# Front block: moving the router-score evacuation of the value/router PSUM banks from DVE to ACT, with the router bias added later on DVE

A Trainium2 kernel in raw Bass, reviewed for correctness before it was run.

## The reference

~~~python
import numpy as np
import jax
import jax.numpy as jnp
def _softmax(x, axis=-1):
    return jax.nn.softmax(x, axis=axis)
def _gelu(x):
    return jax.nn.gelu(x, approximate=True)
def _silu(x):
    return jax.nn.silu(x)
def _sigmoid(x):
    return jax.nn.sigmoid(x)
def _layernorm(x, axis=-1, eps=1e-05):
    m = jnp.mean(x, axis=axis, keepdims=True)
    v = jnp.var(x, axis=axis, keepdims=True)
    return (x - m) / jnp.sqrt(v + eps)
def _scatter_add(tgt, idx, src, axis=0):
    return tgt.at[idx].add(src)
def _segment_sum(src, seg, n):
    return jax.ops.segment_sum(src, seg, n)
kernel_name = 'mk_recurrent_d1_jaxref_r4_06ed44'
def setup_inputs(seed: int=0):
    np.random.seed(seed)
    _w = jnp.asarray
    def _L0_attn_setup():
        import jax, jax.numpy as jnp
        import numpy as np
        import math
        B, Q, D = (2, 512, 256)
        H, R = (16, 12)
        DH = D // H
        RHO = 2.0
        MAX_OFFSET = 6.0
        def _split_heads(y):
            b, q, d = y.shape
            return y.reshape(b, q, H, DH).transpose(0, 2, 1, 3)
        def _sample(seq, pos):
            b, h, q, dh = seq.shape
            low = jnp.clip(jnp.floor(pos), 0, q - 1).astype(jnp.int32)
            high = jnp.clip(jnp.ceil(pos), 0, q - 1).astype(jnp.int32)
            frac = (pos - low.astype(pos.dtype))[..., None]
            bi = jnp.arange(b)[:, None, None, None]
            hi = jnp.arange(h)[None, :, None, None]
            gl = seq[bi, hi, low]
            gh = seq[bi, hi, high]
            return gl * (1.0 - frac) + gh * frac
        key = jax.random.key(seed)
        ks = jax.random.split(key, 16)
        s = 0.02
        inp = {'x': jax.random.normal(ks[0], (B, Q, D), dtype=jnp.float32), 'wq': jax.random.normal(ks[1], (D, D), dtype=jnp.float32) * s, 'bq': jnp.zeros((D,), jnp.float32), 'wk': jax.random.normal(ks[2], (D, D), dtype=jnp.float32) * s, 'bk': jnp.zeros((D,), jnp.float32), 'wv': jax.random.normal(ks[3], (D, D), dtype=jnp.float32) * s, 'bv': jnp.zeros((D,), jnp.float32), 'wo': jax.random.normal(ks[4], (D, D), dtype=jnp.float32) * s, 'bo': jnp.zeros((D,), jnp.float32), 'dw_w': jax.random.normal(ks[5], (D, 1, 3), dtype=jnp.float32) * s, 'dw_b': jnp.zeros((D,), jnp.float32), 'pw_w': jax.random.normal(ks[6], (H * R, D), dtype=jnp.float32) * s, 'pw_b': jnp.zeros((H * R,), jnp.float32), 'rel_scale': jnp.asarray(0.1, jnp.float32)}
        return inp
    _L0_attn_in = _L0_attn_setup()
    def _L0_ffn_setup():
        import jax, jax.numpy as jnp
        import numpy as np
        D, H, N, K = (256, 512, 8, 2)
        B, S = (4, 512)
        key = jax.random.key(seed)
        ks = jax.random.split(key, 4)
        x = jax.random.normal(ks[0], (B, S, D), dtype=jnp.float32)
        Wr = jax.random.normal(ks[1], (N, D), dtype=jnp.float32) / np.sqrt(D)
        br = jnp.zeros((N,), jnp.float32)
        Wl1 = jax.random.normal(ks[2], (N, D, 2 * H), dtype=jnp.float32) / np.sqrt(D)
        bl1 = jnp.zeros((N, 2 * H), jnp.float32)
        Wl2 = jax.random.normal(ks[3], (N, H, D), dtype=jnp.float32) / np.sqrt(H)
        bl2 = jnp.zeros((N, D), jnp.float32)
        biases_N = jnp.zeros((N,), jnp.float32)
        return {'x': x, 'Wr': Wr, 'br': br, 'Wl1': Wl1, 'bl1': bl1, 'Wl2': Wl2, 'bl2': bl2, 'biases_N': biases_N}
    _L0_ffn_in = _L0_ffn_setup()
    _d = {'L0_attn_x': _L0_attn_in['x'], 'L0_attn_wq': _L0_attn_in['wq'], 'L0_attn_bq': _L0_attn_in['bq'], 'L0_attn_wk': _L0_attn_in['wk'], 'L0_attn_bk': _L0_attn_in['bk'], 'L0_attn_wv': _L0_attn_in['wv'], 'L0_attn_bv': _L0_attn_in['bv'], 'L0_attn_wo': _L0_attn_in['wo'], 'L0_attn_bo': _L0_attn_in['bo'], 'L0_attn_dw_w': _L0_attn_in['dw_w'], 'L0_attn_dw_b': _L0_attn_in['dw_b'], 'L0_attn_pw_w': _L0_attn_in['pw_w'], 'L0_attn_pw_b': _L0_attn_in['pw_b'], 'L0_attn_rel_scale': _L0_attn_in['rel_scale'], 'L0_ffn_Wr': _L0_ffn_in['Wr'], 'L0_ffn_br': _L0_ffn_in['br'], 'L0_ffn_Wl1': _L0_ffn_in['Wl1'], 'L0_ffn_bl1': _L0_ffn_in['bl1'], 'L0_ffn_Wl2': _L0_ffn_in['Wl2'], 'L0_ffn_bl2': _L0_ffn_in['bl2'], 'L0_ffn_biases_N': _L0_ffn_in['biases_N']}
    _x0 = _d['L0_attn_x']
    _d['L0_attn_x'] = jax.random.normal(jax.random.fold_in(jax.random.key(seed), 1), (2, 4096, 256), dtype=_x0.dtype)
    del _x0
    return _d
def reference(L0_attn_x, L0_attn_wq, L0_attn_bq, L0_attn_wk, L0_attn_bk, L0_attn_wv, L0_attn_bv, L0_attn_wo, L0_attn_bo, L0_attn_dw_w, L0_attn_dw_b, L0_attn_pw_w, L0_attn_pw_b, L0_attn_rel_scale, L0_ffn_Wr, L0_ffn_br, L0_ffn_Wl1, L0_ffn_bl1, L0_ffn_Wl2, L0_ffn_bl2, L0_ffn_biases_N):
    def _L0_attn_ref(x, wq, bq, wk, bk, wv, bv, wo, bo, dw_w, dw_b, pw_w, pw_b, rel_scale):
        import jax, jax.numpy as jnp
        import numpy as np
        import math
        B, Q, D = (2, 512, 256)
        H, R = (16, 12)
        DH = D // H
        RHO = 2.0
        MAX_OFFSET = 6.0
        def _split_heads(y):
            b, q, d = y.shape
            return y.reshape(b, q, H, DH).transpose(0, 2, 1, 3)
        def _sample(seq, pos):
            b, h, q, dh = seq.shape
            low = jnp.clip(jnp.floor(pos), 0, q - 1).astype(jnp.int32)
            high = jnp.clip(jnp.ceil(pos), 0, q - 1).astype(jnp.int32)
            frac = (pos - low.astype(pos.dtype))[..., None]
            bi = jnp.arange(b)[:, None, None, None]
            hi = jnp.arange(h)[None, :, None, None]
            gl = seq[bi, hi, low]
            gh = seq[bi, hi, high]
            return gl * (1.0 - frac) + gh * frac
        b, q, d = x.shape
        q_lin = x @ wq.T + bq
        qh = _split_heads(q_lin)
        kh = _split_heads(x @ wk.T + bk)
        vh = _split_heads(x @ wv.T + bv)
        feat = q_lin.transpose(0, 2, 1)
        dw = jax.lax.conv_general_dilated(feat, dw_w, window_strides=(1,), padding=[(1, 1)], feature_group_count=D, dimension_numbers=('NCH', 'OIH', 'NCH'))
        dw = dw + dw_b[None, :, None]
        g = jax.nn.gelu(dw, approximate=False)
        off = jnp.einsum('od,bdq->boq', pw_w, g) + pw_b[None, :, None]
        off = off.transpose(0, 2, 1).reshape(b, q, H, R).transpose(0, 2, 1, 3)
        off = jnp.tanh(off) * MAX_OFFSET
        base = jnp.arange(q, dtype=x.dtype)[None, None, :, None]
        anchor = jnp.linspace(-RHO, RHO, R, dtype=x.dtype)[None, None, None, :]
        positions = jnp.clip(base + anchor + off, 0.0, q - 1.0)
        sk = _sample(kh, positions)
        sv = _sample(vh, positions)
        scores = jnp.einsum('bhqd,bhqrd->bhqr', qh, sk) / math.sqrt(DH)
        rel = positions - jnp.arange(q, dtype=x.dtype)[None, None, :, None]
        scores = scores - rel_scale * jnp.abs(rel)
        attn = jax.nn.softmax(scores, axis=-1)
        out = jnp.einsum('bhqr,bhqrd->bhqd', attn, sv)
        out = out.transpose(0, 2, 1, 3).reshape(b, q, d)
        return out @ wo.T + bo
    def _L0_ffn_ref(x, Wr, br, Wl1, bl1, Wl2, bl2, biases_N):
        import jax, jax.numpy as jnp
        import numpy as np
        D, H, N, K = (256, 512, 8, 2)
        B, S = (4, 512)
        Bb, Ss, Dd = x.shape
        scores_BSN = jnp.einsum('bsd,nd->bsn', x, Wr) + br
        w_BSN = jax.nn.softmax(scores_BSN, axis=-1)
        _, idx_BSK = jax.lax.top_k(scores_BSN + biases_N[None, None, :], K)
        val_BSK = jnp.take_along_axis(w_BSN, idx_BSK, axis=-1)
        val_BSK = val_BSK / jnp.sum(val_BSK, axis=-1, keepdims=True)
        M = Bb * Ss
        x_MD = x.reshape(M, Dd)
        idx_MK = idx_BSK.reshape(M, K)
        val_MK = val_BSK.reshape(M, K)
        h_NM2H = jnp.einsum('md,ndh->nmh', x_MD, Wl1) + bl1[:, None, :]
        a_NMH, b_NMH = (h_NM2H[..., :H], h_NM2H[..., H:])
        y_NMD = jnp.einsum('nmh,nhd->nmd', jax.nn.silu(a_NMH) * b_NMH, Wl2) + bl2[:, None, :]
        ew_MN = jnp.zeros((M, N), x.dtype)
        ew_MN = ew_MN.at[jnp.arange(M)[:, None], idx_MK].set(val_MK)
        y_MD = jnp.einsum('mn,nmd->md', ew_MN, y_NMD)
        return y_MD.reshape(Bb, Ss, Dd)
    x = L0_attn_x
    xn = _layernorm(x, axis=-1)
    s = _L0_attn_ref(xn, L0_attn_wq, L0_attn_bq, L0_attn_wk, L0_attn_bk, L0_attn_wv, L0_attn_bv, L0_attn_wo, L0_attn_bo, L0_attn_dw_w, L0_attn_dw_b, L0_attn_pw_w, L0_attn_pw_b, L0_attn_rel_scale)
    g = _silu(_L0_ffn_ref(xn, L0_ffn_Wr, L0_ffn_br, L0_ffn_Wl1, L0_ffn_bl1, L0_ffn_Wl2, L0_ffn_bl2, L0_ffn_biases_N))
    x = x + s * g
    return x
_drawn_inputs = setup_inputs
def setup_inputs(seed=0):
    import zlib
    import numpy as np
    out = dict(_drawn_inputs(seed))
    spreads = {'L0_attn_bq': (0.0, 0.8),
     'L0_attn_bk': (0.0, 0.8),
     'L0_attn_bv': (0.0, 0.8),
     'L0_attn_bo': (0.0, 0.342),
     'L0_attn_dw_b': (0.0, 0.8),
     'L0_attn_pw_b': (0.0, 0.8),
     'L0_ffn_br': (0.0, 0.8),
     'L0_ffn_bl1': (0.0, 0.8),
     'L0_ffn_bl2': (0.0, 0.8),
     'L0_ffn_biases_N': (0.0, 0.8)}
    factors = {'L0_attn_wq': 8.0,
     'L0_attn_wk': 8.0,
     'L0_attn_wv': 4.7,
     'L0_attn_wo': 3.979,
     'L0_attn_dw_w': 8.0,
     'L0_attn_pw_w': 8.0}
    for name, (base, spread) in spreads.items():
        noise = np.random.default_rng([zlib.crc32(name.encode()), seed]).standard_normal(out[name].shape)
        drawn = base * np.exp(spread * noise) if base else spread * noise
        out[name] = jnp.asarray(drawn.astype(out[name].dtype))
    for name, factor in factors.items():
        out[name] = (out[name] * factor).astype(out[name].dtype)
    return out
~~~

## The kernel before

This version failed with a data race:

~~~text
PsumBankConflict: PSUM bank conflict (core 0): DVE READ(pS) and the earlier Activation READ(pS) both use PSUM bank 0, partitions 0-31, and nothing orders them: the earlier instruction is Activation instruction #10 and engine DVE is only synchronized with Activation instructions through #8. Two engines may not access one 2048-byte PSUM bank within the same 32-partition quadrant at the same time, reads included and whether or not their bytes overlap (here partitions 0-127 on Activation and 0-127 on DVE): the bank is one single-ported RAM per partition and the hardware does not arbitrate. On trn2 the NEFF runs to completion and NRT reports TRAINIUM_NC_ERROR_TYPE_PSUM_COLLISION (NRT_EXEC_COMPLETED_WITH_ERR, code 1004), a colliding read can return corrupted data and a colliding Activation or DVE write is mostly dropped; measured for every pairing of a PE write, an Activation read or write and a DVE read or write in one block, clean across quadrants and across banks. Order the two with a semaphore wait, or put them on different banks. (neuron-cc's scheduler fences such pairs, in a pass concourse does not run; Tile serializes the accesses to each PSUM bank.)
Prior Instruction I-540 : ACT Activation wait:S[vr_done]>=1 out=[dt.float32@stage_set+4096:[[6144, 128], [1, 512]]] in=[dt.float32@pS_set:[[2048, 128], [512, 2], [1, 256]], 0, 1, 0] func=ActivationFunctionType.Identity  update:S[v_ready]++1
[cut]
~~~

Parts that the change does not touch are left out, as marked.

~~~python
from contextlib import ExitStack
import concourse.bass as bass
import numpy as np
from concourse import mybir
P = 128
F32 = mybir.dt.float32
BF16 = mybir.dt.bfloat16
I32 = mybir.dt.int32
U32 = mybir.dt.uint32
ACT = mybir.ActivationFunctionType
ALU = mybir.AluOpType
AX = mybir.AxisListType
ds = bass.ds
BATCH, SEQ, D = 2, 4096, 256
TOKENS = BATCH * SEQ
TILES = TOKENS // P
KC = D // P
HEADS, SAMPLES = 16, 12
DH = D // HEADS
HR = HEADS * SAMPLES
RHO, MAX_OFFSET = 2.0, 6.0
REACH = int(RHO + MAX_OFFSET)
LN_EPS = 1e-5
EXPERTS, HID, TOPK = 8, 512, 2
NB = 3
HC = HID // P
GROUP = 4
GTOK = GROUP * P
GROUPS_PER_SEQ = SEQ // GTOK
SLOT_PAIRS = TOKENS * TOPK // (2 * P) + EXPERTS
PAIR = 2 * P
SLOTS = SLOT_PAIRS * PAIR
LOW = P
HIGH = SLOTS // LOW
ONE_HOT = 8
CHUNKS = TOKENS * TOPK // (P * ONE_HOT)
COUNT_AT = 3
PLACE_AT = COUNT_AT + 2
YSLOTS = 8
FSLOTS = 5
STEPS = TILES // GROUP
TH = GROUP * HEADS
PAIRS = TH * SAMPLES
NJ = 2 * REACH + 1
KNOTS = 2 * REACH
SCALE = float(DH) ** -0.5
BATCHED = 4
HSLOTS = 4
LAG = 2
BLOCKS = 4
RB = SAMPLES // BLOCKS
BQ = BLOCKS * TH
BLOCK_KNOTS = KNOTS - BLOCKS
PARTS = BLOCK_KNOTS + 2
SUB = 32
SUBS = P // SUB
KEYS = SUB + 2 * REACH
BAND = HEADS * KEYS
ROWS = 2 * KEYS
HPAIRS = HEADS // 2
HALF = HPAIRS * DH
RG = P // (2 * DH)
SLOPES = P + 2 * REACH - 1
SKEYS = SUB + 2 * REACH - 1
S_ROW = SKEYS * HPAIRS
S_PITCH = S_ROW + HPAIRS
VROWS = TOKENS + P
LEAD = 12
STEP_PAIRS = 5
ROUND_STEPS = 4
ROUND_PAIRS = ROUND_STEPS * STEP_PAIRS
ROUNDS = (SLOT_PAIRS - LEAD) // ROUND_PAIRS
BESIDE = (SLOT_PAIRS - LEAD) // 2
BAND_SKEW = BAND - 1
# ... lines 75 to 94 left out
def front_block(nc, io, dram, keep):
    with ExitStack() as ctx:
        def sb(name, shape, dt=F32):
            return ctx.enter_context(nc.sbuf_tensor(name, shape, dt))
        def ps(name, shape, dt=F32):
            return ctx.enter_context(nc.psum_tensor(name, shape, dt))
        def sem(name):
            return ctx.enter_context(nc.semaphore(name))
        qT, kT, scores = keep["qT"], keep["kT"], keep["scores"]
        TE = [P, TILES, EXPERTS]
        TE_F = TILES * EXPERTS
        GROUP_F = GROUP * D
        LOW_F, HIGH_F = 2 * ONE_HOT * LOW, 2 * ONE_HOT * HIGH
# ... lines 108 to 113 left out
        SX_F = 2 * (SUBS // 2) * S_ROW
# ... lines 115 to 121 left out
        wvr = sb("wvr", [P, KC, D + EXPERTS])
        br_bc = sb("br_bc", [P, EXPERTS])
        bqk_col = sb("bqk_col", [P, 2 * KC])
        zeros = sb("zeros", [P, D])
# ... lines 126 to 173 left out
        qm = sb("qm", [P, 2, KC, 2 * SUBS, 2, SUB])
        pS = ps("pS", [P, RG, 512])
        pQK = ps("pQK", [P, KC, GTOK])
        pOff = ps("pOff", [P, 512])
        pInv = ps("pInv", [P, 512])
        pCount = pInv[:, HIGH:HIGH + 2 * EXPERTS]
        weights_in = sem("weights_in")
        bias_loaded = sem("bias_loaded")
        bias_zeroed = sem("bias_zeroed")
# ... lines 183 to 194 left out
        xnT_ready = sem("xnT_ready")
        vr_done = sem("vr_done")
        v_ready = sem("v_ready")
        r_ready = sem("r_ready")
        v_stored = [sem(f"v_stored{u}") for u in range(2)]
        ln_chain = sem("ln_chain")
# ... lines 201 to 225 left out
        TAIL = VROWS - TOKENS - REACH
        HALVES = SUBS // 2
        STORES = 16 * 2 * 2
        WEIGHTS = 16 * 5
        ROUTE_WEIGHTS = WEIGHTS + 16 * 5
        CONSTS = 9
# ... lines 232 to 242 left out
        def _(sp):
# ... lines 244 to 271 left out
            sp.wait_ge(bias_zeroed, 1)
            sp.dma_start(bias_in[0:1, D:], io["b_o"][None, :]).then_inc(bias_loaded, 16)
            for n in range(STEPS):
                store_xn(n)
# ... lines 276 to 279 left out
                if n == 1:
                    sp.dma_start(sel_bias[:], io["sel_bias"].partition_broadcast(P)).then_inc(weights_in, 16)
                    sp.dma_start(dw_w[:], io["dw_w"].rearrange("(k p) n -> p k n", p=P)).then_inc(weights_in, 16)
                    sp.dma_start(dw_b[:], io["dw_b"].rearrange("(k p) -> p k", p=P),
                                 allow_slow_non_contiguous=True).then_inc(weights_in, 16)
                    sp.dma_start(pw_w[:], io["pw_wT"].rearrange("(k p) n -> p k n", p=P)).then_inc(weights_in, 16)
                    sp.dma_start(pw_b[:], io["pw_b"].partition_broadcast(P)).then_inc(weights_in, 16)
            store_v(STEPS - 1)
            sp.wait_ge(bias_chain, 2 * NB - 1)
# ... lines 289 to 321 left out
            nc.gpsimd.iota(high_i[:], pattern=[[1, HIGH]], base=0, channel_multiplier=0).then_inc(consts, 1)
            nc.gpsimd.iota(token_i[:].rearrange("p (k t) -> p k t", k=TOPK), pattern=[[0, TOPK], [P, TILES]], base=0,
                           channel_multiplier=1).then_inc(consts, 1)
        @block.scalar
        def _(act):
            act.dma_start(wvr[:], io["w_vrT"].rearrange("(k p) n -> p k n", p=P)).then_inc(weights_in, 16)
            act.dma_start(wqk[:, :, 0:D], io["w_qkT"].rearrange("(k p) n -> p k n", p=P)[:, :, 0:D]).then_inc(weights_in, 16)
            act.dma_start(wqk[:, :, D:], io["w_qkT"].rearrange("(k p) n -> p k n", p=P)[:, :, D:]).then_inc(weights_in, 16)
            act.dma_start(br_bc[:], io["b_r"].partition_broadcast(P)).then_inc(weights_in, 16)
            act.dma_start(bqk_col[:], io["b_qk"].rearrange("(k p) -> p k", p=P),
                          allow_slow_non_contiguous=True).then_inc(weights_in, 16)
            def root(n):
                act.wait_ge(var_ready, n + 1)
                nc.scalar.activation(std[:], var[:], ACT.Sqrt).then_inc(std_ready, 1)
            def evacuate_x(n):
                act.wait_ge(xT_done, n + 1)
                nc.scalar.activation(qT[:, :, qcol(n):qcol(n) + GTOK], pQK[:], ACT.Identity).then_inc(xnT_ready, 1)
            def evacuate_v(n):
                if n >= 2:
                    act.wait_ge(v_stored[n % 2], 16 * (n // 2))
                for b in range(2):
                    act.wait_ge(vr_done, 2 * n + b + 1)
                    nc.scalar.activation(v[:, n % 2, 2 * b:2 * b + 2], pS[:, 2 * b:2 * b + 2, 0:D],
                                         ACT.Identity).then_inc(v_ready, 1)
            def evacuate_k(m):
                for c in range(KC):
                    act.wait_ge(qk_done, 2 * KC * m + c + 1)
                    nc.scalar.activation(kT[:, c, kcol(m):kcol(m) + GTOK], pQK[:, c], ACT.Identity,
                                         bias=bqk_col[:, KC + c:KC + c + 1]).then_inc(qk_ready, 1)
            def evacuate_q(m):
                act.wait_ge(qk_done, 2 * KC * (m + 1))
                for c in range(KC):
                    nc.scalar.activation(qT[:, c, qcol(m):qcol(m) + GTOK], pQK[:, c], ACT.Identity,
                                         bias=bqk_col[:, c:c + 1]).then_inc(qk_ready, 1)
            def mask_q(n, h):
                act.wait_ge(qk_ready, 2 * KC * (n + 1))
                if n > 0:
                    act.wait_ge(s_done, (n - 1) * GROUP + 2 * h + 2)
                col = qcol(n) + h * 2 * P
                for f in range(2):
                    nc.scalar.activation(qm[:, h, :, :, f], qT[:, :, col:col + 2 * P].rearrange("p c (s r) -> p c s r", r=SUB),
                                         ACT.Identity, scale=head_mask[:, f:f + 1]).then_inc(qm_ready, 1)
            def evacuate_s(n, a):
                N = n * GROUP + a
                act.wait_ge(s_done, N + 1)
                if N == 0:
                    for u in range(2):
                        act.wait_ge(v_stored[u], 16 * (STEPS // 2))
                if N >= 2:
                    act.wait_ge(sx_stored[a % 2], STORES * (N // 2))
                for s in range(HALVES):
                    ins = nc.scalar.activation(
                        Sx[:, a % 2, s].rearrange("p (k c g) -> p k c g", c=KC, g=RG),
                        pS[:, :, 0:KC * HALVES * SKEYS].rearrange("p g (c s k) -> p s k c g", c=KC, s=HALVES)[:, s],
                        ACT.Identity)
                ins.then_inc(s_ready, 1)
            def gelu(n):
                act.wait_ge(conv_done, n + 1)
                nc.scalar.activation(conv[:, n % 2], conv[:, n % 2], ACT.Gelu).then_inc(gel_ready, 1)
            def bases(n):
                if n >= 2:
                    act.wait_ge(pos_stored[n % 2], 16 * (n // 2))
                for a in range(GROUP):
                    ins = nc.scalar.activation(pos[:, n % 2, a], anchor[:].rearrange("p h r -> p (h r)"), ACT.Identity,
                                               bias=base_of(n, a))
                ins.then_inc(base_ready, 1)
# ... lines 388 to 392 left out
            for n in range(STEPS):
# ... lines 394 to 396 left out
                evacuate_v(n)
            act.wait_ge(weights_in, ROUTE_WEIGHTS)
            act.wait_ge(mask_set, 1)
            for m in range(2):
# ... lines 401 to 427 left out
        def _(pe):
# ... lines 429 to 437 left out
            def values(n):
                pe.wait_ge(xnT_ready, n + 1)
                if n > 0:
                    pe.wait_ge(r_ready, n)
                for b in range(2):
                    if n > 0:
                        pe.wait_ge(v_ready, 2 * (n - 1) + b + 1)
                    for a in range(2 * b, 2 * b + 2):
                        for c in range(KC):
                            mm = nc.tensor.matmul(pS[:, a, 0:D + EXPERTS], qT[:, c, qcol(n) + a * P:qcol(n) + (a + 1) * P],
                                                  wvr[:, c], start=(c == 0), stop=(c == KC - 1))
                    mm.then_inc(vr_done, 1)
            def project(m, o):
                for c in range(KC):
# ... lines 452 to 460 left out
            def head_scores(n, a):
                N = n * GROUP + a
                pe.wait_ge(qm_ready, (2 * n + a // 2 + 1) * 2)
                pe.wait_ge(k_sloped, min(n + 2, STEPS))
                if N == 0:
                    pe.wait_ge(v_ready, 2 * STEPS)
                    pe.wait_ge(r_ready, STEPS)
                else:
                    pe.wait_ge(s_ready, N)
                for c in range(KC):
                    for s in range(SUBS):
                        col = (c * HALVES + s // 2) * SKEYS
                        key = kcol(n) - REACH + a * P + s * SUB
                        for g in range(RG):
                            rows = slice(2 * DH * g, 2 * DH * (g + 1))
                            mm = nc.tensor.matmul(pS[s % 2 * 2 * SUB:(s % 2 + 1) * 2 * SUB, g, col:col + SKEYS],
                                                  qm[rows, a // 2, c, a % 2 * SUBS + s].rearrange("p f r -> p (f r)"),
                                                  kT[rows, c, key:key + SKEYS], start=True, stop=True)
# ... lines 479 to 502 left out
            transposes(0)
            pe.wait_ge(weights_in, WEIGHTS)
            for n in range(STEPS):
                if n + 1 < STEPS:
                    transposes(n + 1)
                values(n)
            for m in range(2):
                project(m, 0)
                project(m, 1)
            pe.wait_ge(weights_in, ROUTE_WEIGHTS)
            for n in range(STEPS):
                head_scores(n, 0)
# ... lines 515 to 532 left out
        def _(dve):
            V = nc.vector
            def per_expert(ap):
                return ap.unsqueeze(2).broadcast_to(TE)
            def per_tile(ap):
                return ap[:, None, :].broadcast_to(TE)
            CHAIN = 7
            def layernorm(n):
                u = n % 2
                chain = Chain(dve, ln_chain, n * CHAIN)
                dve.wait_ge(x_loaded[u], 16 * (n // 2) + 16)
                if n >= 2:
                    dve.wait_ge(xn_stored[u], 16 * (n // 2))
                    dve.wait_ge(xT_done, n - 1)
                for a in range(GROUP):
                    ins = V.bn_stats(stats[:, a], x_in[:, u, a])
                chain(ins)
                for a in range(GROUP):
                    ins = V.bn_aggr(mv[:, a], stats[:, a])
                chain(ins)
                V.tensor_scalar(var[:], mv[:, :, 1], LN_EPS, None, ALU.add).then_inc(var_ready, 1)
                dve.wait_ge(std_ready, n + 1)
                chain(V.reciprocal(rstd[:], std[:]))
                chain(V.tensor_tensor(std[:], rstd[:], rstd[:], ALU.mult))
                chain(V.tensor_tensor(std[:], std[:], var[:], ALU.mult))
                chain(V.tensor_scalar(std[:], std[:], -0.5, 1.5, ALU.mult, ALU.add))
                chain(V.tensor_tensor(rstd[:], rstd[:], std[:], ALU.mult))
                for a in range(GROUP):
                    ins = V.tensor_scalar(xn[:, u, a], x_in[:, u, a], mv[:, a, 0:1], rstd[:, a:a + 1],
                                          ALU.subtract, ALU.mult)
                ins.then_inc(xn_ready, 1)
            def router_scores(n):
                dve.wait_ge(vr_done, 2 * n + 2)
                V.tensor_tensor(scores[:, n * GROUP:(n + 1) * GROUP, :], pS[:, :, D:D + EXPERTS],
                                br_bc[:, None, :].broadcast_to([P, GROUP, EXPERTS]), ALU.add).then_inc(r_ready, 1)
            def slopes_of_k(m):
                dve.wait_ge(qk_ready, 2 * KC * m + KC)
                V.tensor_tensor(kT[:, :, kcol(m) - 1:kcol(m) - 1 + GTOK], kT[:, :, kcol(m):kcol(m) + GTOK],
                                kT[:, :, kcol(m) - 1:kcol(m) - 1 + GTOK], ALU.subtract).then_inc(k_sloped, 1)
            def convolve(n):
                dve.wait_ge(qk_ready, 2 * KC * min(n + 2, STEPS))
                if n >= 2:
                    dve.wait_ge(off_done, 2 * (n - 2) + 2)
                cc = Chain(dve, conv_chain, n * 2)
                u, col = n % 2, qcol(n)
                for c in range(KC):
                    ins = V.tensor_scalar(conv[:, u, c], qT[:, c, col:col + GTOK], dw_w[:, c, 1:2], dw_b[:, c:c + 1],
                                          ALU.mult, ALU.add)
                cc(ins)
                for c in range(KC):
                    ins = V.scalar_tensor_tensor(conv[:, u, c], qT[:, c, col - 1:col - 1 + GTOK], dw_w[:, c, 0:1],
                                                 conv[:, u, c], ALU.mult, ALU.add)
                cc(ins)
                for c in range(KC):
                    ins = V.scalar_tensor_tensor(conv[:, u, c], qT[:, c, col + 1:col + 1 + GTOK], dw_w[:, c, 2:3],
                                                 conv[:, u, c], ALU.mult, ALU.add)
                ins.then_inc(conv_done, 1)
            def offset_bias(n, h):
                dve.wait_ge(off_done, 2 * n + h + 1)
                V.tensor_tensor(off[:, n % 2, 2 * h:2 * h + 2], pOff[:, 0:2 * HR].rearrange("p (a c) -> p a c", a=2),
                                pw_b[:, None, :].broadcast_to([P, 2, HR]), ALU.add).then_inc(off_ready, 1)
            POS_CHAIN = 2
            def positions(n):
                u = n % 2
                pc = Chain(dve, pos_chain, n * POS_CHAIN)
                dve.wait_ge(tanh_ready, n + 1)
                dve.wait_ge(base_ready, n + 1)
                pc(V.scalar_tensor_tensor(pos[:, u], off[:, u], MAX_OFFSET, pos[:, u], ALU.mult, ALU.add))
                pc(V.tensor_scalar(pos[:, u], pos[:, u], 0.0, float(SEQ - 1), ALU.max, ALU.min))
                for a in range(GROUP):
                    ins = V.tensor_scalar(pos[:, u, a], pos[:, u, a], base_of(n, a), None, ALU.subtract)
                ins.then_inc(pos_ready, 1)
            chain = Chain(dve, route_chain)
            def shift_scores():
                chain(V.tensor_reduce(top[:], scores[:], AX.X, ALU.max))
                V.tensor_tensor(prod, scores[:], per_expert(top[:]), ALU.subtract).then_inc(exp_in, 1)
                chain(V.tensor_tensor(biased, scores[:], per_tile(sel_bias[:]), ALU.add))
            def choose(k):
                if k == 0:
                    for u in range(2):
                        dve.wait_ge(xn_stored[u], 16 * (STEPS // 2))
                    dve.wait_ge(xT_done, STEPS)
                chain(V.tensor_reduce(top[:], biased, AX.X, ALU.max))
                chain(V.tensor_tensor(is_top, biased, per_expert(top[:]), ALU.is_equal))
                chain(V.tensor_tensor(is_top, is_top, per_tile(e_first[:]), ALU.mult))
                chain(V.tensor_reduce(top[:], is_top, AX.X, ALU.max))
                chain(V.tensor_tensor(chosen[k], per_tile(e_first[:]), per_expert(top[:]), ALU.is_equal))
                if k == 0:
                    chain(V.scalar_tensor_tensor(biased.rearrange("p t e -> p (t e)"),
                                                 chosen[0].rearrange("p t e -> p (t e)"), -3.0e38,
                                                 biased.rearrange("p t e -> p (t e)"), ALU.mult, ALU.add))
            def gate_values():
                dve.wait_ge(exp_out, 1)
                for k in range(TOPK):
                    chain(V.tensor_tensor(prod, expw, chosen[k], ALU.mult))
                    chain(V.tensor_reduce(picked[:, k], prod, AX.X, ALU.add))
                chain(V.tensor_tensor(top[:], picked[:, 0], picked[:, 1], ALU.add))
                chain(V.reciprocal(top[:], top[:]))
                for k in range(TOPK):
# ... lines 632 to 639 left out
            def find_slots():
                dve.wait_ge(prefix_ready, 1)
                chain(V.tensor_scalar(rows_i[:], pCount[:, EXPERTS:2 * EXPERTS], float(PAIR - 1), None, ALU.add))
                shift = PAIR.bit_length() - 1
                chain(V.tensor_scalar(rows_i[:], rows_i[:], shift, shift, ALU.logical_shift_right, ALU.logical_shift_left))
# ... lines 645 to 647 left out
                chain(V.tensor_tensor(start[:], start[:], pCount[:, 0:EXPERTS], ALU.add))
                chain(V.tensor_tensor(rank, rank, per_tile(start[:]), ALU.add))
                for k in range(TOPK):
                    chain(V.tensor_tensor(prod, rank, chosen[k], ALU.mult))
# ... lines 652 to 654 left out
                shift = LOW.bit_length() - 1
                chain(V.tensor_scalar(high_part[:], slot_i[:], shift, None, ALU.logical_shift_right))
                V.tensor_copy(slot_high[:], high_part[:].rearrange("p k t -> p (k t)"))
                chain(V.tensor_scalar(slot_i[:], slot_i[:], LOW - 1, None, ALU.bitwise_and))
                chain(V.tensor_copy(slot_low[:], slot_i[:].rearrange("p k t -> p (k t)")))
            def experts_of_pairs():
                chain(V.tensor_scalar(tile_exp[:], tile_row[:], ends[0:1, 0:1], None, ALU.is_ge))
                for e in range(1, EXPERTS - 1):
                    chain(V.scalar_tensor_tensor(tile_exp[:], tile_row[:], ends[0:1, e:e + 1], tile_exp[:],
                                                 ALU.is_ge, ALU.add))
                V.tensor_copy(keep["tile_exp"][:], tile_exp[:])
            def place(m):
# ... lines 667 to 670 left out
                if m >= 2:
                    dve.wait_ge(placed, m - 1)
                V.tensor_tensor(is_low[:, k], low_row[:, None, :].broadcast_to([P, ONE_HOT, LOW]),
                                slot_low[:, c:c + ONE_HOT].unsqueeze(2).broadcast_to([P, ONE_HOT, LOW]), ALU.is_equal)
                for i in range(ONE_HOT):
                    ins = V.tensor_scalar(at_high[:, k, i], high_row[:], slot_high[:, c + i:c + i + 1],
                                          token[:, c + i:c + i + 1], ALU.is_equal, ALU.mult)
                ins.then_inc(one_hot, 1)
            V.memset(bias_in[:, D:], 0.0).then_inc(bias_zeroed, 1)
            layernorm(0)
            for b in range(BATCH):
                for col in (b * (SEQ + 2), b * (SEQ + 2) + SEQ + 1):
                    V.memset(qT[:, :, col:col + 1], 0.0)
            for col, n in ((0, REACH), (REACH + SEQ, 1), (REACH + SEQ + 1 + SEQ, REACH)):
                V.memset(kT[:, :, col:col + n], 0.0)
            for r, a in enumerate(anchors()):
                V.memset(anchor[:, :, r:r + 1], a)
            V.memset(zero_te[:], 0.0)
            layernorm(1)
            dve.wait_ge(bias_loaded, 32)
            parts = Chain(dve, bias_chain)
            for k in range(NB):
                parts(V.tensor_copy(bias_part[:, k], bias_in))
                if k < NB - 1:
                    parts(V.tensor_tensor(bias_in, bias_in, bias_part[:, k], ALU.subtract))
            dve.wait_ge(weights_in, WEIGHTS)
            router_scores(0)
            for n in range(2, STEPS):
                layernorm(n)
                router_scores(n - 1)
            dve.wait_ge(consts, CONSTS)
            chain(V.tensor_scalar(head_i[:], head_i[:], DH.bit_length() - 1, 1, ALU.logical_shift_right, ALU.bitwise_and))
            chain(V.tensor_copy(head_f[:], head_i[:]))
            for f in range(2):
                ins = V.tensor_scalar(head_mask[:, f:f + 1], head_f[:], float(f), None, ALU.is_equal)
            ins.then_inc(mask_set, 1)
            V.tensor_copy(e_first[:], rows_i[:])
            V.tensor_copy(tile_row[:], keep["tile_exp"][:])
            V.tensor_copy(low_row[:], low_i[:])
            V.tensor_copy(high_row[:], high_i[:])
            V.tensor_copy(token[:], token_i[:])
            chain(V.tensor_copy(base[:], base_i[:]))
            router_scores(STEPS - 1)
            dve.wait_ge(weights_in, ROUTE_WEIGHTS)
            dve.wait_ge(r_ready, STEPS)
            shift_scores()
            slopes_of_k(0)
            slopes_of_k(1)
            for n in range(STEPS):
                if n >= 2:
                    positions(n - 2)
                convolve(n)
                if n == 0:
                    choose(0)
                if n == 1:
                    choose(1)
                if n + 2 < STEPS:
                    slopes_of_k(n + 2)
                if n > 0:
                    offset_bias(n - 1, 0)
                if n == 2:
                    gate_values()
                if n == COUNT_AT:
                    count_rows()
                if n == COUNT_AT + 1:
                    find_slots()
                for m in chunks_of(n)[:1]:
                    place(m)
                if n > 0:
# ... lines 740 to 750 left out
def mix_block(nc, io, dram, keep):
    with ExitStack() as ctx:
        def sb(name, shape, dt=F32):
            return ctx.enter_context(nc.sbuf_tensor(name, shape, dt))
        def ps(name, shape, dt=F32):
            return ctx.enter_context(nc.psum_tensor(name, shape, dt))
        def sem(name):
            return ctx.enter_context(nc.semaphore(name))
        W2_F, W1_F, HID_F = HC * EXPERTS * D, 2 * KC * 2 * HID, HSLOTS * HC * PAIR
        ACT_F, ROW_F = 2 * HC * PAIR, 2 * 2 * D
        MOE_F = TILES * D
# ... lines 762 to 797 left out
        G = gslope[:, :, 1:KNOTS + 1]
# ... lines 799 to 876 left out
        LAST = STEPS - 1
        BATCHES = KNOTS // BATCHED
        CHAIN = 5 + 7 + 2 * BATCHES + 2
        FIRST_GATES = 10
        PREPARE_AFTER = (2, 8)
        EXPONENT_AFTER = (3, 10)
        END = BESIDE + 2
        END_STORED = END - 3
# ... lines 885 to 960 left out
        def _(pool):
            def load_xs(n, u):
                for s in range(2):
                    nc.gpsimd.indirect_dma_start(
                        out=xs[:, u, s], out_offset=None, in_=dram["xn"],
                        in_offset=bass.IndirectOffsetOnAxis(ap=keep["inv"][:, 2 * n + s:2 * n + s + 1], axis=0)).then_inc(
                            xs_loaded[u], 16)
# ... lines 968 to 1041 left out
            for c in range(TILES):
# ... lines 1043 to 1045 left out
                for k in range(TOPK):
                    nc.gpsimd.indirect_dma_start(
                        out=yk[:, c % YSLOTS, k], out_offset=None, in_=dram["ys"],
                        in_offset=bass.IndirectOffsetOnAxis(ap=keep["slot"][:, k, c:c + 1], axis=0)).then_inc(
                            y_loaded[c % YSLOTS], 16)
# ... lines 1051 to 1058 left out
        def _(act):
            def evacuate_x(n):
                act.wait_ge(xsT_done, n + 1)
                nc.scalar.activation(xsT[:], pX[:], ACT.Identity).then_inc(xsT_ready, 1)
            def silu(n, u, pair):
                act.wait_ge(b1_loaded[u], 16 * pair + 16)
# ... lines 1065 to 1070 left out
            def evacuate_b(n, h, u):
# ... lines 1072 to 1074 left out
                for c in range(HC):
                    ins = nc.scalar.activation(hid[:, h, c], pB[:, c], ACT.Identity, bias=b1[:, u, HC + c:HC + c + 1])
                ins.then_inc(b_ready, 1)
            def evacuate_y(n, u, pair):
                act.wait_ge(y_done, n + 1)
                if not (isinstance(n, int) and n < 2):
                    act.wait_ge(ys_stored[u], 16 * pair)
                nc.scalar.activation(ys[:, u], pY[:], ACT.Identity).then_inc(ys_ready, 1)
            def evacuate_band(t, c):
                act.wait_ge(bt_done, t * KC + c + 1)
                act.wait_ge(pv_done, t * KC + c + 1)
                nc.scalar.activation(bandT[0:ROWS, c * SUBS:(c + 1) * SUBS], pBT[0:ROWS], ACT.Identity).then_inc(bt_ready, 1)
            def evacuate_out(t):
                act.wait_ge(pv_done, KC * t + 2 * KC)
                for c in range(KC):
                    ins = nc.scalar.activation(outT[:, c], pO[:, 0, c * P:(c + 1) * P], ACT.Identity, bias=bv[:, c:c + 1])
                ins.then_inc(outT_ready, 1)
            def evacuate_proj(t, u, half_t):
# ... lines 1093 to 1095 left out
                elif not (isinstance(t, int) and t < 2):
                    act.wait_ge(pj_stored[u], 16 * half_t)
                nc.scalar.activation(pj[:, u], pO[:, 1], ACT.Identity).then_inc(pj_ready, 1)
            def by_block(ap):
                return ap.rearrange("p (b t r) -> p t b r", b=BLOCKS, r=RB)
            def by_token(ap):
                return ap.rearrange("p (t b r) -> p t b r", b=BLOCKS, r=RB)
            def prepare(it):
# ... lines 1104 to 1106 left out
                for b in range(BLOCKS):
                    ins = nc.scalar.activation(posT[:, b].rearrange("p (t r) -> p t r", r=RB), by_token(posn[:])[:, :, b],
                                               ACT.Identity, bias=shift[:, b:b + 1])
                ins.then_inc(posT_ready, 1)
                act.wait_ge(s_loaded, 16 * 2 * it + 16 * 2)
                for dst, first in ((base, 0), (last4, KNOTS - BLOCKS)):
                    nc.scalar.activation(dst[:].rearrange("p b (g h) -> p g b h", h=HPAIRS), slope[:, :, first:first + BLOCKS],
                                         ACT.Identity)
                nc.scalar.activation(tail4[:, BLOCKS - 1].rearrange("p (g h) -> p g h", h=HPAIRS), slope[:, :, KNOTS - 1],
                                     ACT.Identity).then_inc(ends_taken, 1)
                dist = parts[:, PARTS - 1]
                nc.scalar.activation(by_block(dist), by_token(posn[:]), ACT.Abs).then_inc(dist_set, 1)
                act.wait_ge(dist_set, it + 1)
                nc.scalar.activation(dist, dist, ACT.Identity, scale=rel_neg[:, 0:1]).then_inc(dist_ready, 1)
            def exponent(it):
                act.wait_ge(shift_ready, it + 1)
                if not (isinstance(it, int) and it == 0):
                    act.wait_ge(w_ready, it)
                nc.scalar.activation(by_token(prob[:]), by_block(score[:]), ACT.Exp, scale=SCALE).then_inc(prob_ready, 1)
            def period(n, h, pair, t=None, before=None):
                u = h % 2
                if t is not None:
                    evacuate_band(t, 0)
                    if before is not None:
                        evacuate_proj(*before)
                    evacuate_band(t, 1)
# ... lines 1133 to 1135 left out
                if not (isinstance(n, int) and n >= SLOT_PAIRS - 1):
                    evacuate_x(n + 1)
                if t is not None:
                    evacuate_out(t)
                if not (isinstance(n, int) and (n < LAG or n >= SLOT_PAIRS + LAG)):
# ... lines 1141 to 1154 left out
            def round_of(i):
                for j in range(ROUND_PAIRS):
# ... lines 1157 to 1162 left out
                    if isinstance(i, int) and t == 0:
                        before = None
                    if j % 2:
                        period(n, j % HSLOTS, pair)
# ... lines 1167 to 1175 left out
            def scale_y(c):
                act.wait_ge(y_loaded[c % YSLOTS], 16 * TOPK * (c // YSLOTS + 1))
                nc.scalar.activation(moe[:, c], yk[:, c % YSLOTS, 0], ACT.Identity, scale=keep["gate"][:, 0, c:c + 1]).then_inc(
                    y_scaled, 1)
            def gate_rows(g):
# ... lines 1181 to 1205 left out
        def _(pe):
# ... lines 1207 to 1259 left out
            def open_w2(n, u, pair):
                pe.wait_ge(b2_loaded[u], 16 * pair + 16)
                pe.wait_ge(hid_ready, n + 1)
                if not (isinstance(n, int) and n == 0):
                    pe.wait_ge(ys_ready, n)
            def period(n, h, pair, t=None, f=0, half_t=None, after=True):
                u = h % 2
                lagging = not (isinstance(n, int) and (n < LAG or n >= SLOT_PAIRS + LAG))
                whole = not (isinstance(n, int) and n >= SLOT_PAIRS)
                if whole:
# ... lines 1270 to 1273 left out
                    times_w1(pA, u, 0, range(0, 2))
                if t is not None:
                    transpose_band(t, f, half_t, 0)
                if whole:
                    times_w1(pA, u, 0, range(2, 4)).then_inc(a_done, 1)
                if lagging:
                    e = expert(n - LAG)
                if t is not None and after:
                    project(t - 1)
                if whole:
                    if not (isinstance(n, int) and n == 0):
                        pe.wait_ge(b_ready, n)
                    times_w1(pB, u, 1, range(0, 2))
                if t is not None:
                    transpose_band(t, f, half_t, 1)
                if whole:
                    times_w1(pB, u, 1, range(2, 4)).then_inc(b_done, 1)
                if whole and not (isinstance(n, int) and n == SLOT_PAIRS - 1):
                    transpose_x(n + 1, 1 - u, pair + u)
                if t is not None:
                    times_v(t, f, half_t, 0)
                if lagging:
                    open_w2(n - LAG, u, pair - 1)
                    times_w2(e, (h - LAG) % HSLOTS, u, 0)
                if t is not None:
                    times_v(t, f, half_t, 1)
                if lagging:
# ... lines 1301 to 1326 left out
        def _(dve):
            V = nc.vector
# ... lines 1329 to 1335 left out
            dve.wait_ge(rel_in, 16)
            V.tensor_scalar(rel_neg[:], rel[:], -1.0 / SCALE, None, ALU.mult).then_inc(rel_set, 1)
            def gate_hidden(n, h):
                dve.wait_ge(a_ready, n + 1)
# ... lines 1340 to 1343 left out
            def each_sample(ap):
                return ap.unsqueeze(2).broadcast_to([P, TH, SAMPLES])
            def bends(it):
                dve.wait_ge(s_loaded, 16 * 2 * it + 16 * 2)
# ... lines 1348 to 1354 left out
            def each_in_block(ap):
                return ap.unsqueeze(2).broadcast_to([P, BQ, RB])
            def products(it, some):
                if 0 in some:
# ... lines 1359 to 1365 left out
                return ins
            def scores(it, chain, also=None):
                dve.wait_ge(ends_taken, it + 1)
                V.tensor_tensor(in_block(parts[:, BLOCK_KNOTS]), in_block(posT[:].rearrange("p b q -> p (b q)")),
# ... lines 1370 to 1455 left out
            PLACES = ("products", "scores", "weights 0", "weights 2", "end")
# ... lines 1457 to 1487 left out
def build(nc, io):
    dram = {
        "xn": nc.dram_tensor("xn_rows", [TOKENS, D], F32).ap(),
        "S": nc.dram_tensor("S_rows", [2, TOKENS, S_PITCH], F32).ap(),
        "v": nc.dram_tensor("v_rows", [VROWS, D], F32).ap(),
        "pos": nc.dram_tensor("pos_rows", [TOKENS, HR], F32).ap(),
        "ys": nc.dram_tensor("ys_slots", [SLOTS, D], F32).ap(),
        "bias": nc.dram_tensor("bias_parts", [NB, EXPERTS, 2 * D], BF16).ap(),
        "band": nc.dram_tensor("band_rows", [TOKENS, BAND], F32).ap(),
        "proj": nc.dram_tensor("proj_rows", [TOKENS, D], F32).ap(),
    }
    with ExitStack() as ctx:
        def sb(name, shape, dt=F32):
            return ctx.enter_context(nc.sbuf_tensor(name, shape, dt))
# ... lines 1502 to 1508 left out
        with nc.sbuf_tensor("scores", [P, TILES, EXPERTS], F32) as scores, \
                nc.sbuf_tensor("qT", [P, KC, BATCH * (SEQ + 2)], F32) as qT, \
                nc.sbuf_tensor("kT", [P, KC, TOKENS + 1 + 2 * REACH], F32) as kT:
# ... lines 1512 to 1514 left out
def kernel(**inputs):
# ... lines 1516 to 1543 left out
    io = {k: nc.dram_tensor(f"in_{k}", v.shape, F32, kind="ExternalInput").ap() for k, v in arrays.items()}
    io["out"] = nc.dram_tensor("out", (TOKENS, D), F32, kind="ExternalOutput").ap()
# ... lines 1546 to 1549 left out
~~~

## The change

The value projection and the router logits share the four banks of `pS`, and two engines were emptying them at once. The change gives every read of `pS` to the Activation engine: after the two value copies of a step, one more `activation` copies the eight router columns of all four banks into `scores` and raises `r_ready`. The router bias `br_bc` is no longer added per step. DVE adds it once, over the whole `scores` tensor, at the head of `shift_scores`.

~~~diff
--- before.py
+++ after.py
@@ -342,8 +342,10 @@
                 for b in range(2):
                     act.wait_ge(vr_done, 2 * n + b + 1)
                     nc.scalar.activation(v[:, n % 2, 2 * b:2 * b + 2], pS[:, 2 * b:2 * b + 2, 0:D],
                                          ACT.Identity).then_inc(v_ready, 1)
+                nc.scalar.activation(scores[:, n * GROUP:(n + 1) * GROUP, :], pS[:, :, D:D + EXPERTS],
+                                     ACT.Identity).then_inc(r_ready, 1)
             def evacuate_k(m):
                 for c in range(KC):
                     act.wait_ge(qk_done, 2 * KC * m + c + 1)
                     nc.scalar.activation(kT[:, c, kcol(m):kcol(m) + GTOK], pQK[:, c], ACT.Identity,
@@ -560,12 +562,8 @@
                 for a in range(GROUP):
                     ins = V.tensor_scalar(xn[:, u, a], x_in[:, u, a], mv[:, a, 0:1], rstd[:, a:a + 1],
                                           ALU.subtract, ALU.mult)
                 ins.then_inc(xn_ready, 1)
-            def router_scores(n):
-                dve.wait_ge(vr_done, 2 * n + 2)
-                V.tensor_tensor(scores[:, n * GROUP:(n + 1) * GROUP, :], pS[:, :, D:D + EXPERTS],
-                                br_bc[:, None, :].broadcast_to([P, GROUP, EXPERTS]), ALU.add).then_inc(r_ready, 1)
             def slopes_of_k(m):
                 dve.wait_ge(qk_ready, 2 * KC * m + KC)
                 V.tensor_tensor(kT[:, :, kcol(m) - 1:kcol(m) - 1 + GTOK], kT[:, :, kcol(m):kcol(m) + GTOK],
                                 kT[:, :, kcol(m) - 1:kcol(m) - 1 + GTOK], ALU.subtract).then_inc(k_sloped, 1)
@@ -603,8 +601,10 @@
                     ins = V.tensor_scalar(pos[:, u, a], pos[:, u, a], base_of(n, a), None, ALU.subtract)
                 ins.then_inc(pos_ready, 1)
             chain = Chain(dve, route_chain)
             def shift_scores():
+                dve.wait_ge(r_ready, STEPS)
+                chain(V.tensor_tensor(scores[:], scores[:], per_tile(br_bc[:]), ALU.add))
                 chain(V.tensor_reduce(top[:], scores[:], AX.X, ALU.max))
                 V.tensor_tensor(prod, scores[:], per_expert(top[:]), ALU.subtract).then_inc(exp_in, 1)
                 chain(V.tensor_tensor(biased, scores[:], per_tile(sel_bias[:]), ALU.add))
             def choose(k):
@@ -692,13 +692,10 @@
             for k in range(NB):
                 parts(V.tensor_copy(bias_part[:, k], bias_in))
                 if k < NB - 1:
                     parts(V.tensor_tensor(bias_in, bias_in, bias_part[:, k], ALU.subtract))
-            dve.wait_ge(weights_in, WEIGHTS)
-            router_scores(0)
             for n in range(2, STEPS):
                 layernorm(n)
-                router_scores(n - 1)
             dve.wait_ge(consts, CONSTS)
             chain(V.tensor_scalar(head_i[:], head_i[:], DH.bit_length() - 1, 1, ALU.logical_shift_right, ALU.bitwise_and))
             chain(V.tensor_copy(head_f[:], head_i[:]))
             for f in range(2):
@@ -709,11 +706,9 @@
             V.tensor_copy(low_row[:], low_i[:])
             V.tensor_copy(high_row[:], high_i[:])
             V.tensor_copy(token[:], token_i[:])
             chain(V.tensor_copy(base[:], base_i[:]))
-            router_scores(STEPS - 1)
             dve.wait_ge(weights_in, ROUTE_WEIGHTS)
-            dve.wait_ge(r_ready, STEPS)
             shift_scores()
             slopes_of_k(0)
             slopes_of_k(1)
             for n in range(STEPS):
~~~

## The check

The check is the build for the chip, then a run in the instruction-level simulator with its race detector on. The run must end, and the outputs must be finite and agree with the reference within bounds. The ways it can end:

A. it passes
B. a data race: two accesses to the same memory (SBUF, PSUM or DRAM) that nothing orders, a PSUM bank conflict among them
C. a semaphore race: a wait that different increments can meet, or an increment or clear that is not ordered with a wait and can change what the wait sees
D. deadlock or hang: instructions wait on each other for ever, whether the build finds the cycle, the simulator stops, or the run times out
E. NaN or inf turns up in an output or on the way
F. wrong values: finite, but they differ from the reference by more than the check allows
G. a read of memory that was never written or still holds another tile's data, or an access out of bounds
H. the build refuses the kernel: no space, an operand or instruction that the hardware rules do not allow, or a check of the builder such as low-precision accumulation
I. the chip stops the program with an error

## The review, before the run

**The conflict on `pS`.** In the visible front block, DVE no longer reads `pS`. `evacuate_v`, the new copy and `evacuate_s` are all ACT instructions, so no two reading engines meet. DVE's remaining visible PSUM reads are `pOff` and `pCount` (in `pInv`), which are different banks.

**PE writes against the new ACT read.**
- The copy reads banks 0-3, columns 256:264. The `b = 1` pass has already waited `vr_done >= 2n+2`, so all four banks of step n are complete.
- PE reuses them in `values(n+1)` only after `pe.wait_ge(r_ready, n)` with n advanced by one, that is n+1 increments. The copy raises the n+1st.
- `head_scores(0, 0)` waits `v_ready >= 32` and `r_ready >= 16`. With STEPS = 16, ACT gives exactly 32 and 16.

**`scores`.** ACT writes tiles 4n to 4n+3, and 16 trips fill all 64. DVE reads them after `dve.wait_ge(r_ready, STEPS)`. The in-place add is chained before the first `tensor_reduce`, so same-engine read-after-write is covered. All three old `router_scores` calls and the definition are gone.

**`br_bc`.** The removed `WEIGHTS` wait is replaced by `dve.wait_ge(weights_in, ROUTE_WEIGHTS)` ahead of `shift_scores`. That is 160, all ten loads, so no partial count can satisfy it. The DVE code between the old and new positions reads constants under `consts`, not weights.

**Ordering lost with the DVE increments.** PE used to learn DVE progress through `r_ready`.
- `head_scores` still waits `k_sloped`, raised by DVE after the `base` copy and the halo memsets. ACT learns it in turn through `s_done`.
- `anchor` and `head_mask` reach ACT through `mask_set`.
- DVE's reuse of `xn` has its own `xT_done` and `xn_stored` waits and never needed `vr_done`.

**Deadlock.**
- The new ACT instruction needs only `vr_done`, which the preceding copy already required.
- DVE loses a wait in each trip.
- ACT's post-loop `mask_set` wait is met before DVE blocks on `r_ready`. The `ROUTE_WEIGHTS` loads are issued at `n == 1`.
- No new cycle appears.

**Chain counts.** `route_chain` gains one step. `Chain(dve, route_chain)` is called in program order, so its waits shift together. A literal count on `route_chain` in an omitted line would break, but the visible cross-engine handoffs use separate semaphores such as `exp_in`, `exp_out` and `prefix_ready`.

**Shapes and legality.** `RG` = 4 = `GROUP`, so the input is [128, 4, 8] with a 512-element step and the output is [128, 4, 8] contiguous, both fp32. The value copy already reads two banks in one instruction, and the Trainium skill's advanced-details page says trn2 allows one instruction to read several PSUM banks. `per_tile(br_bc[:])` has the same form as `per_tile(sel_bias[:])`. No buffer is added.

**Uninitialised reads.** The matmuls write columns 0:264 of each bank with `start` on the first of two K chunks, so 256:264 is defined.

**Numerics.** An fp32 Identity copy followed by the fp32 add gives the same sum as the fused read. Top-two choice, gates and the softmax shift all come after the bias, as in the reference. The selection bias is still added separately.

**Least trusted place.** The old run stopped at the first value evacuation, so that run did not exercise anything later. The mix block's `pO` appears to hold both the attention output and the projection in one bank, and its PE waits are omitted. The same holds for the omitted ACT order around `bases` and `mask_q`. The visible waits there (`qm_ready`, `s_ready`, `s_done`) count correctly: `mask_q(n, h)` waits 4(n-1)+2h+2, which is the last reader of that half of `qm`.

Chances: A 0.80, B 0.08, C 0.02, D 0.03, E 0.01, F 0.03, G 0.01, H 0.01, I 0.01.

Forecast: A

## The result

The version failed with a data race.

~~~text
RaceCondition: Single-core race (core 0)
WRITE(kT) without proper synchronization with prior op READ(kT) which is DVE instruction #329, but this WRITE is only synchronized with DVE instructions through #328.
Prior Instruction I-4972 : DVE TensorTensor wait:S[qk_ready]>=2 out=[dt.float32@kT_set+7:[[16418, 128], [8209, 2], [1, 512]]] in=[dt.float32@kT_set+8:[[16418, 128], [8209, 2], [1, 512]], dt.float32@kT_set+7:[[16418, 128], [8209, 2], [1, 512]]] op=AluOpType.subtract  update:S[k_sloped]++1
Current Instruction I-4974 : DVE TensorTensor wait:S[qk_ready]>=6 out=[dt.float32@kT_set+519:[[16418, 128], [8209, 2], [1, 512]]] in=[dt.float32@kT_set+520:[[16418, 128], [8209, 2], [1, 512]], dt.float32@kT_set+519:[[16418, 128], [8209, 2], [1, 512]]] op=AluOpType.subtract  update:S[k_sloped]++1
~~~

## The repair

A later version passed the same check. Against the failing version:

~~~diff
--- before.py
+++ after.py
@@ -559,18 +559,20 @@
                 chain(V.tensor_tensor(std[:], std[:], var[:], ALU.mult))
                 chain(V.tensor_scalar(std[:], std[:], -0.5, 1.5, ALU.mult, ALU.add))
                 chain(V.tensor_tensor(rstd[:], rstd[:], std[:], ALU.mult))
                 for a in range(GROUP):
                     ins = V.tensor_scalar(xn[:, u, a], x_in[:, u, a], mv[:, a, 0:1], rstd[:, a:a + 1],
                                           ALU.subtract, ALU.mult)
                 ins.then_inc(xn_ready, 1)
             def slopes_of_k(m):
                 dve.wait_ge(qk_ready, 2 * KC * m + KC)
+                if m > 0:
+                    dve.wait_ge(k_sloped, m)
                 V.tensor_tensor(kT[:, :, kcol(m) - 1:kcol(m) - 1 + GTOK], kT[:, :, kcol(m):kcol(m) + GTOK],
                                 kT[:, :, kcol(m) - 1:kcol(m) - 1 + GTOK], ALU.subtract).then_inc(k_sloped, 1)
             def convolve(n):
                 dve.wait_ge(qk_ready, 2 * KC * min(n + 2, STEPS))
                 if n >= 2:
                     dve.wait_ge(off_done, 2 * (n - 2) + 2)
                 cc = Chain(dve, conv_chain, n * 2)
                 u, col = n % 2, qcol(n)
                 for c in range(KC):
~~~

## Why

The fault is in two adjacent DVE instructions, both from `slopes_of_k`, called as `slopes_of_k(0)` and then `slopes_of_k(1)`. Each call replaces keys in place by differences. It reads `kT[:, :, kcol(m):kcol(m) + GTOK]` and the same range one column lower, and writes the lower range.

The tool's operands give the columns, with `GTOK` = 512. The prior instruction waits `qk_ready>=2`, which is `2 * KC * m + KC` for m = 0. It reads columns 8 to 519 and 7 to 518, and writes 7 to 518. The current instruction waits `qk_ready>=6`, which is m = 1. It reads 520 to 1031 and 519 to 1030, and writes 519 to 1030.

The two calls share column 519, once in each of the two `KC` chunks. Call 0 reads it as the upper neighbour of its last difference. Call 1 overwrites it with its own first difference. This is a write after a read. Call 0 writes nothing that call 1 reads, so there is no read after write between them.

Nothing visible orders that read before that write. The only wait in call 1 is on `qk_ready`, which ACT raises in `evacuate_k` and `evacuate_q`. Those wait on `qk_done`, and no visible line makes them wait for call 0. Call 0 does raise `k_sloped`, but the only visible waiter on it is PE in `head_scores`.

Hence DVE is known to have finished through #328 and not #329. The last DVE instruction before call 0 is the chained `biased` add in `shift_scores`. Its wait probably accounts for #328, though the body of `Chain` is left out.

The change under review did not create this. The function and both calls stand unchanged in the version before it. That run stopped earlier, at the PSUM bank conflict on `pS`. This run no longer reports that conflict and reached a pair that had been there all along. The extra chained add in `shift_scores` lies before both calls and orders neither against the other.

The repair adds two lines to `slopes_of_k`: `if m > 0:` and `dve.wait_ge(k_sloped, m)`. Each call raises `k_sloped` by one on completion, so call m starts only when calls 0 to m-1 have finished. Call 0 has then read column 519 before call 1 writes it. The awaited increments come from earlier instructions in the same DVE queue, so the wait can always be met.

This is a real ordering of the hazard, not a way round the detector. The repair's diff holds nothing else, and that version passed.

For m of 2 and above the wait may be redundant. A `convolve` with its `cc` steps stands between successive calls in the loop, and that may already order them. The evidence does not settle this, because only the first pair was reported and the repair guards every pair at once.

## On a chip

Probably no harm, though nothing shown measures this case. By the access patterns, the write of column 519 trails its read by 513 elements in each chunk, and the Trainium skill's page on VectorE perf modes draws the next DVE op as issuing only after the last input of the one before is consumed. The same page adds that a next op that is not held starts earlier, without saying by how much, and by its model call 1 is not held, so this is an inference. The stale results that page measured without a semaphore are reads after writes, not a write after a read.

## The review in hindsight

The forecast was A, with 0.08 on B. What went wrong is an omission. The sentence "`head_scores` still waits `k_sloped`, raised by DVE after the `base` copy and the halo memsets" is true, but it looks at `k_sloped` only as a signal from DVE to other engines. The review nowhere asked whether successive DVE calls on `kT` depend on each other.

The visible code showed that they do. `slopes_of_k(0)` and `slopes_of_k(1)` stand on adjacent lines. The upper read ends at `kcol(m) + GTOK - 1`, and the next call's write starts at `kcol(m + 1) - 1`. Within a sequence these are the same column, and between calls 0 and 1 the only visible wait is on `qk_ready`, raised by ACT.

The review examined same-engine order for `scores` alone. It rightly said the old run "did not exercise anything later", but then put its distrust in the mix block and in the order around `bases` and `mask_q`, not in unchanged DVE code that was visible.

Its account of the changed lines was not contradicted: the conflict on `pS` was not reported again.

## What to carry to other kernels

When a fix clears an early failure, the code behind it may never have been checked; review unchanged lines after the old stopping point as closely as the changed ones. For an in-place shift or difference over tiles, write out the first and last column of each call: the halo one call reads can be the first column the next call writes. Being on one engine did not make these two DVE instructions ordered for this race detector: no wait covered the earlier one, and a write after a read was enough to fail.
